# A change to a kernel

A Trainium2 kernel in raw Bass. Each change is traced through the code before it is run; then its result is given, and at the end why.

## The inputs

The reference program's inputs, by name, type and shape:

~~~text
L0_attn_x: float32 [8, 1024, 256]
L0_attn_conv1_w: float32 [1024, 1, 5]
L0_attn_conv1_b: float32 [1024]
L0_attn_conv2_w: float32 [256, 4, 5]
L0_attn_conv2_b: float32 [256]
L0_attn_ln0_g: float32 [256]
L0_attn_ln0_b: float32 [256]
L0_attn_Wq: float32 [4, 256, 256]
L0_attn_bq: float32 [4, 256]
L0_attn_Wk: float32 [4, 256, 256]
L0_attn_bk: float32 [4, 256]
L0_attn_Wv: float32 [4, 256, 256]
L0_attn_bv: float32 [4, 256]
L0_attn_lnA_g: float32 [4, 256]
L0_attn_lnA_b: float32 [4, 256]
L0_attn_W1: float32 [256, 1024]
L0_attn_b1: float32 [1024]
L0_attn_W2: float32 [1024, 256]
L0_attn_b2: float32 [256]
L0_attn_ln2_g: float32 [256]
L0_attn_ln2_b: float32 [256]
L0_ffn_fc1_A: float32 [64, 256, 64]
L0_ffn_fc1_B: float32 [64, 64, 1024]
L0_ffn_fc2_A: float32 [64, 1024, 64]
L0_ffn_fc2_B: float32 [64, 64, 256]
L0_ffn_fc1_logits: float32 [64]
L0_ffn_fc2_logits: float32 [64]
~~~

## The kernel

This version passes the check below. Parts that the changes do not touch are left out, as marked.

~~~python
import concourse.bass as bass
from concourse import mybir
from contextlib import ExitStack
F32 = mybir.dt.float32
F32R = mybir.dt.float32r
I32 = mybir.dt.int32
ALU = mybir.AluOpType
ACT = mybir.ActivationFunctionType
X = mybir.AxisListType.X
P = 128
class Waits:
    def __init__(self, eng):
        self.eng, self.reached = eng, {}
    def wait_ge(self, sem, value):
        if value > self.reached.get(sem, 0):
            self.eng.wait_ge(sem, value)
            self.reached[sem] = value
# ... lines 18 to 22 left out
def flat(t):
    return t[:, :, :].rearrange("p a b -> p (a b)")
def conv_phase(nc, x, bands1, bands2, conv1_b, conv2_b, eye, u0, comp, tri, w_col, picks, prep, keep, d_u0):
    PAIRS, _, width = x.shape
    S = 4
    CP = bands1.shape[1] // (2 * P)
# ... lines 29 to 31 left out
    H = 32 * CP
    ROWS = 4
    HID = 6
    TILES = 2 * MT * S
# ... lines 36 to 38 left out
    ctx = ExitStack()
    with ctx:
        sb = lambda n, s, d=F32: ctx.enter_context(nc.sbuf_tensor(n, s, d))
        pb = lambda n, s: ctx.enter_context(nc.psum_tensor(n, s, F32))
        sem = lambda n: ctx.enter_context(nc.semaphore("conv_" + n))
# ... lines 44 to 46 left out
        bias1 = sb("bias1", [P, CP * ROWS])
        bias2 = sb("bias2", [P, CP])
        identity = keep["identity"]
# ... lines 50 to 86 left out
        def sync(e):
            w = Waits(e)
            def load(q):
                l = q % 2
                for k in range(PARTS):
                    w.wait_ge(s_convT, CP * (q - 2) + (k + 1) * CP // PARTS)
                    cols = slice(k * width // PARTS, (k + 1) * width // PARTS)
                    e.dma_start(flat(xs[l])[:, cols], x[q:q + 1].rearrange("q p n -> (q p) n")[:, cols]).then_inc(d_x[l][k], 16)
# ... lines 95 to 106 left out
            for q in range(PAIRS):
# ... lines 108 to 110 left out
                if q == 0:
                    w.wait_ge(d_h[0], 16)
                    e.dma_start(flat(keep["u_next"]), u0[0:1, :, :].rearrange("a p f -> (a p) f")).then_inc(d_first_u, 16)
# ... lines 114 to 162 left out
        def tensor(e):
# ... lines 164 to 197 left out
            for n in range(STEPS + LAG):
                if n < STEPS:
                    conv1(n)
                if n == 1:
                    rank.tensor(e)
                    w.wait_ge(rank.s_v, rank.ROW + 1)
# ... lines 204 to 209 left out
        def scalar(e):
            w = Waits(e)
            e.dma_start(band1_parts[0], part(bands1)[0]).then_inc(d_band1[0], 16)
            e.dma_start(identity[:, :], eye).then_inc(d_eye, 16)
            e.dma_start(bias1[:, :], conv1_b).then_inc(d_bias1, 16)
            rank.scalar_loads(e)
            e.dma_start(band2_parts[0], part(bands2)[0]).then_inc(d_band2[0], 16)
            e.dma_start(bias2[:, :], conv2_b).then_inc(d_bias2, 16)
            rank.scalar(e)
            for k in range(1, PARTS):
                e.dma_start(band1_parts[k], part(bands1)[k]).then_inc(d_band1[k], 16)
                e.dma_start(band2_parts[k], part(bands2)[k]).then_inc(d_band2[k], 16)
            def gelu(n):
# ... lines 223 to 225 left out
                for j in range(ROWS):
                    w.wait_ge(s_hid, ROWS * n + j + 1)
                    e.activation(hidden[:, r, j, :, 0:G], hid_of(n, j)[:, :].rearrange("p (b g) -> p b g", b=2), ACT.Gelu,
                                 bias=bias1[:, ROWS * cp + j:ROWS * cp + j + 1]).then_inc(s_hidden, 1)
# ... lines 230 to 290 left out
class Rank:
    def __init__(self, nc, ctx, comp, tri, w_col, picks, rows_ps, picks_ps):
        sb = lambda n, s, d=F32: ctx.enter_context(nc.sbuf_tensor(n, s, d))
        self.comp, self.tri, self.w_col, self.picks = comp, tri, w_col, picks
        self.rows_ps, self.picks_ps = rows_ps, picks_ps
        N = self.N = comp["logits"].shape[1] // 2
        K = self.K = picks.shape[1] // 2
        self.row, self.col = sb("logit_row", [N, 2, N]), sb("logit_col", [N, 2])
        self.before, self.index = sb("before", [N, N]), sb("index", [N, 1 + K])
        self.more, self.same = sb("more", [N, 2, N]), sb("same", [N, 2, N])
        self.rank, self.top, self.expo = sb("rank", [N, 2]), sb("top", [N, 2]), sb("expo", [N, 2])
# ... lines 302 to 304 left out
        sem = lambda n: ctx.enter_context(nc.semaphore("rank_" + n))
        self.d_in, self.s_ones, self.s_v, self.s_exp, self.s_mm = (sem(n) for n in ("in", "ones", "v", "exp", "mm"))
    def scalar_loads(self, e):
        e.dma_start(self.row[:, :, :].rearrange("n a b -> n (a b)"),
                    self.comp["logits"].partition_broadcast(self.N)).then_inc(self.d_in, 16)
        e.dma_start(self.col[:, :], self.comp["logit_col"]).then_inc(self.d_in, 16)
        e.dma_start(self.before[:, :], self.tri).then_inc(self.d_in, 16)
        e.dma_start(self.index[:, :], self.comp["index"]).then_inc(self.d_in, 16)
    def scalar(self, e):
        e.wait_ge(self.s_v, self.LESS_TOP)
# ... lines 315 to 318 left out
    def vector(self, e):
# ... lines 320 to 345 left out
        e.tensor_copy(self.picks[:, :], self.picks_ps[0:1, 0:2 * K]).then_inc(v, 1)
# ... lines 347 to 351 left out
        for f in range(2):
            for half in range(2):
                rows = slice(R * half, R * half + R)
                e.tensor_scalar(self.w_col[rows, f, :],
                                self.w_row[rows, f, :].rearrange("p (a two) -> p a two", two=2)[:, :, half],
                                self.inv_sum[rows, f:f + 1], None, ALU.mult).then_inc(v, 1)
    def tensor(self, e):
        K = self.K
        e.wait_ge(self.s_v, self.PLACES)
# ... lines 361 to 364 left out
class Prep:
    def __init__(self, wqkv, gains, shifts, bqk, bv, head_block, w_split, bias_qk, bias_v):
        self.wqkv, self.gains, self.shifts, self.bqk, self.bv, self.head_block = wqkv, gains, shifts, bqk, bv, head_block
        self.w_split, self.bias_qk, self.bias_v = w_split, bias_qk, bias_v
        self.L, self.CB = wqkv.shape[0], 2
        self.N = wqkv.shape[2] // self.CB
        self.H = self.N // 3
    def allocate(self, nc, ctx, ps):
        sb = lambda n, s, d=F32: ctx.enter_context(nc.sbuf_tensor(n, s, d))
        sem = lambda n: ctx.enter_context(nc.semaphore("prep_" + n))
        L, CB, N = self.L, self.CB, self.N
        self.ps = ps
        self.raw = sb("w_raw", [P, L, CB, N])
# ... lines 378 to 384 left out
        self.s_hi, self.s_lo, self.s_bias, self.s_v = sem("hi"), sem("lo"), sem("bias"), sem("v")
    def due(self, n, after):
        return [l for l in range(self.L) if n == 2 + 6 * l + after]
    def sync(self, e):
        for l in range(self.L):
            e.dma_start(self.raw[:, l, :, :].rearrange("p c n -> p (c n)"), self.wqkv[l:l + 1].rearrange(
                "l p n -> (l p) n")).then_inc(self.d_raw[l], 16)
    def scalar_loads(self, e):
        e.dma_start(self.gain[:, :], self.gains).then_inc(self.d_in, 16)
        e.dma_start(flat(self.shift), self.shifts).then_inc(self.d_in, 16)
        e.dma_start(self.qk_in[:, :], self.bqk).then_inc(self.d_in, 16)
        e.dma_start(flat(self.v_in), self.bv).then_inc(self.d_in, 16)
        e.dma_start(self.block[:, :], self.head_block).then_inc(self.d_in, 16)
    def gpsimd(self, e, l):
# ... lines 399 to 402 left out
        for cb in range(self.CB):
            k = l * self.CB + cb
            i = e.tensor_scalar(self.parts[:, 0, cb, :], self.raw[:, l, cb, :], self.gain[:, k:k + 1], None, ALU.mult)
        i.then_inc(self.s_hi, 1)
    def gpsimd_first(self, e, w_first, done):
        e.wait_ge(self.d_out, 16)
        e.dma_start(w_first[:, :, :, :], self.w_split[0:1].rearrange("l p (a c n) -> (l p) a c n", a=2,
                                                                      c=self.CB)).then_inc(done, 16)
    def vector(self, e, l):
        e.wait_ge(self.s_hi, l + 1)
        for cb in range(self.CB):
            k = l * self.CB + cb
            i = e.scalar_tensor_tensor(self.parts[:, 1, cb, :], self.raw[:, l, cb, :], self.gain[:, k:k + 1],
                                       self.parts[:, 0, cb, :].bitcast(F32), ALU.mult, ALU.subtract)
        i.then_inc(self.s_lo, 1)
    def scalar(self, e, l):
        e.wait_ge(self.s_lo, l + 1)
        e.dma_start(self.w_split[l:l + 1].rearrange("l p n -> (l p) n"),
# ... lines 421 to 423 left out
    def tensor(self, e):
        CB, H = self.CB, self.H
        e.wait_ge(self.d_in, 5 * 16)
        for l in range(self.L):
            e.wait_ge(self.d_raw[l], 16)
            for kind in range(2):
                for db in range(CB):
                    at, c = (2 * l + kind) * CB + db, kind * H + db * P
                    for cb in range(CB):
                        e.matmul(self.ps[:, at:at + 1], self.raw[:, l, cb, c:c + P], self.shift[:, l * CB + cb, 0:1],
                                 start=cb == 0, stop=cb == CB - 1)
            for db in range(CB):
                for i in range(4):
                    at, c = 4 * self.L + (l * CB + db) * 32, 2 * H + (2 * i + db) * 32
                    for cb in range(CB):
                        m = e.matmul(self.ps[32 * i:32 * i + 32, at:at + 32], self.shift[:, l * CB + cb, :],
                                     self.raw[:, l, cb, c:c + 32], start=cb == 0, stop=cb == CB - 1)
        m.then_inc(self.s_bias, 1)
    def vector_biases(self, e):
        L = self.L
        e.wait_ge(self.s_bias, 1)
        e.tensor_tensor(self.bias_qk[:, :], self.ps[:, 0:4 * L], self.qk_in[:, :], ALU.add)
        e.tensor_tensor(flat(self.v_in), self.ps[:, 4 * L:4 * L + 64 * L], flat(self.v_in), ALU.add).then_inc(self.s_v, 1)
# ... lines 447 to 453 stand in the diff
    DUOS = TILES // 2
    CB = H // P
    NH = 16
    HD = H // NH
    LANES = 2
    TQ = 512
    QH = T // TQ
    HT = TILES // QH
    GR = 4
    D = P // GR
    UNITS = B * L
    PAIR = LANES * L
    RING = 4
    DEN = T // GR
    ctx = ExitStack()
    with ctx:
        sb = lambda n, s, d=F32: ctx.enter_context(nc.sbuf_tensor(n, s, d))
        pb = lambda n, s: ctx.enter_context(nc.psum_tensor(n, s, F32))
        sem = lambda n: ctx.enter_context(nc.semaphore("att_" + n))
        w_all = [keep["w_first"], sb("w_second", [P, 2, CB, 3 * H], F32R)]
        gain = sb("gain", [P, L * CB])
        shift = sb("shift", [P, L * CB])
        cos_k = sb("cos_k", [P, TILES, H])
        sin_k = sb("sin_k", [P, TILES, H])
        cos_q = sb("cos_q", [P, CB, T])
        sin_q = sb("sin_q", [P, CB, T])
        identity = keep["identity"]
# ... lines 481 to 484 left out
        u_next = keep["u_next"]
        y = [sb(f"yB{s}", [P, TILES, H]) for s in range(LANES)]
        res = [sb(f"res{s}", [P, CB, T]) for s in range(LANES)]
        hT_hi = sb("hT_hi", [P, CB, T], F32R)
        hT_lo = sb("hT_lo", [P, CB, T], F32R)
        gkT = sb("gkT", [P, CB, T])
# ... lines 491 to 493 left out
        gT = sb("gT", [P, CB, T])
        qc = sb("qc", [P, CB, T])
        qs = sb("qs", [P, CB, T])
# ... lines 497 to 511 left out
        minus_half = sb("minus_halfB", [P, HT])
        offset = sb("offset", [P, TILES])
        minus_mean = sb("minus_mean", [P, TILES])
        big = [pb(f"big{i}", [P, 512]) for i in range(GR)]
        ring = [pb(f"ring{i}", [P, 512]) for i in range(RING)]
# ... lines 517 to 523 stand in the diff
        s_ksum, s_km, s_den, s_dens, s_dent, s_z = (sem(n) for n in ("ksum", "km", "den", "dens", "dent", "z"))
        s_kv, s_kvm, s_kvw, s_rot, s_kvr = (sem(n) for n in ("kv", "kvm", "kvw", "rot", "kvr"))
        s_out, s_att, s_back, s_hb, s_scaled, s_y = (sem(n) for n in ("out", "att", "back", "hb", "scaled", "y"))
        s_stats, s_mom, s_var, s_rstd, s_off, s_unit = (sem(n) for n in ("stats", "mom", "var", "rstd", "off", "unit"))
        lane = lambda n: n % LANES
# ... lines 529 to 548 left out
        def ring_empty(n, kind, b):
            k = turn_of(n, kind, b) - RING
            while k >= 0:
                before, i = TURN[k % len(TURN)]
                m = unit_in(k // len(TURN), before)
                if 0 <= m < UNITS:
# ... lines 555 to 558 left out
        def sync(e):
            w = Waits(e)
            def load_u(n):
                w.wait_ge(s_hT, 4 * (n - 1 if lane(n) else n - PAIR + 1) + 4)
                w.wait_ge(d_u0[lane(n)], 16 * (n // PAIR + 1))
                e.dma_start(u_next[:, :, :], rows_of(u_in, batch_of(n))).then_inc(d_un, 16)
            def store(n):
                w.wait_ge(s_unit, 8 * n + 8)
                e.dma_start(rows_of(u_out, batch_of(n)), y[lane(n)][:, :, :]).then_inc(d_sent[lane(n)], 16)
            e.dma_start(shift[:, :], tables["shift_col"]).then_inc(d_consts, 16)
            load_u(1)
            for n in range(UNITS + LANES):
                if n < UNITS and layer(n) == 0 and n >= 1:
                    following = n + 1 if lane(n) == 0 else n + PAIR - 1
                    if following < UNITS:
# ... lines 574 to 584 stand in the diff
                w.wait_ge(s_v, 8 * (i - 1))
                e.dma_start(w_all[i % 2][:, :, :, :], w_split[i % L:i % L + 1].rearrange(
                    "l p (a c n) -> (l p) a c n", a=2, c=CB)).then_inc(d_w[i % 2], 16)
            e.memset(zero[:, :], 0.0)
            e.memset(minus_half[:, :], -0.5)
            e.memset(gelu_shift[:, :], 0.21)
            e.memset(tiny[:, :], 1e-6)
            e.memset(k_sums[:, :, QH:QH + 1], 0.21 * T)
# ... lines 593 to 597 left out
            def rotate_q(n, x, db):
# ... lines 599 to 604 left out
                e.tensor_tensor(to(qc), g, table_q(n, cos_q, db, x), ALU.mult)
                e.tensor_tensor(to(qs), g, table_q(n, sin_q, db, x), ALU.mult).then_inc(s_qr, 1)
# ... lines 607 to 614 left out
            for n in range(UNITS + 1):
                if n < UNITS and lane(n) == 0 and 2 <= n // LANES + 1 < B // LANES * L:
                    load_w(n // LANES + 1)
                if n < UNITS:
# ... lines 619 to 624 left out
                if n < UNITS:
# ... lines 626 to 628 left out
                if n < UNITS:
                    rotate_q(n, 1, 1)
        def tensor(e):
            w = Waits(e)
            def weights(n, col, width):
                i = n // LANES
                w.wait_ge(d_w[i % 2], 16 * ((i + 1) // 2))
                return [[w_all[i % 2][:, a, cb, col:col + width] for a in range(2)] for cb in range(CB)]
            def turn_u(n, x):
                src = u_next if layer(n) == 0 else y[lane(n)]
# ... lines 639 to 642 left out
                for cb in range(CB):
                    bank = big[2 * x + cb]
                    w.wait_ge(s_vs, 4 * (n - 1) + 2 * x + cb + 1)
                    for t in range(HT):
                        m = e.transpose(bank[:, t * P:(t + 1) * P], src[:, tile_at(n, x, t), cb * P:(cb + 1) * P],
                                        identity[:, :])
# ... lines 649 to 658 left out
            def turn_k(n, u):
# ... lines 660 to 662 left out
                for t in range(2):
                    for db in range(CB):
                        m = e.transpose(bank[:, t * H + db * P:t * H + (db + 1) * P],
                                        gkT[:, db, (2 * u + t) * P:(2 * u + t + 1) * P], identity[:, :])
                m.then_inc(s_kt, 1)
            def values(n, u):
# ... lines 669 to 676 left out
                m.then_inc(s_v, 1)
# ... lines 678 to 779 left out
        def scalar(e):
            w = Waits(e)
            for done, dst, src in ((d_cos_k, cos_k, rope["cos_k"]), (d_sin_k, sin_k, rope["sin_k"])):
                e.dma_start(flat(dst), src).then_inc(done, 16)
            e.dma_start(gain[:, :], tables["gains"]).then_inc(d_consts, 16)
            e.dma_start(rot[:, :], tables["rot"]).then_inc(d_consts, 16)
            e.dma_start(flat(kv_mask), tables["kv_mask"]).then_inc(d_consts, 16)
            e.dma_start(flat(mean_mask), tables["mean_mask"]).then_inc(d_consts, 16)
            for done, dst, src in ((d_cos_q, cos_q, rope["cos_q"]), (d_sin_q, sin_q, rope["sin_q"])):
                e.dma_start(flat(dst), src).then_inc(done, 16)
            def split_u(n, x):
                for cb in range(CB):
                    w.wait_ge(s_hT, 4 * n + 2 * x + cb + 1)
                    w.wait_ge(s_v, 4 * (n - 1) + 2 * x + 2)
                    e.activation(hT_hi[:, cb, half(x)], big[2 * x + cb][:, :], ACT.Copy).then_inc(s_hi, 1)
            def gelu_k(n, x):
                for db in range(CB):
                    at = (layer(n) * 2 + 1) * CB + db
# ... lines 798 to 801 left out
                    e.activation(gkT[:, db, half(x)], ring_of(n, "k", 2 * x + db)[:, :], ACT.Gelu,
                                 bias=bias_qk[:, at:at + 1], accum_out=k_sums[:, db, x:x + 1]).then_inc(s_gk, 1)
# ... lines 804 to 810 left out
            def gelu_q(n, x):
                for db in range(CB):
                    at = layer(n) * 2 * CB + db
                    bank = ring_of(n, "q", 2 * x + db)
                    w.wait_ge(s_q, 4 * n + 2 * x + db + 1)
                    e.activation(bank[:, :], bank[:, :], ACT.Gelu, bias=bias_qk[:, at:at + 1]).then_inc(s_gelu, 1)
# ... lines 817 to 820 left out
            def copy_v(n, u):
                w.wait_ge(s_v, 4 * n + u + 1)
# ... lines 823 to 830 left out
            def unit(n, o):
                s, t, x = lane(n), o // 2, o % 2
                at = tile_at(n, x, t)
# ... lines 834 to 869 left out
        def vector(e):
# ... lines 871 to 876 left out
            def keep(n, x):
# ... lines 878 to 884 left out
            def rotate_k(n, u):
                bank, at = ring_of(n, "kt", u), duo_at(n, u)
# ... lines 887 to 893 left out
                e.scalar_tensor_tensor(kc[:, u, :], bank[:, :], 0.21, table(cos_k), ALU.add, ALU.mult)
                e.scalar_tensor_tensor(pairs(kr[:, u, :]), pairs(bank[:, :])[:, :, ::-1], 0.21, pairs(table(sin_k)),
# ... lines 896 to 900 left out
            def scale(n, t):
# ... lines 902 to 904 left out
                if layer(n) == 0:
                    w.wait_ge(d_sent[s], 16 * (n // PAIR))
# ... lines 907 to 914 left out
            def add_h(n, t):
                s = lane(n)
                at = tile_at(n, 0, t)
                step = tile_at(n, 1, t) - at
                two = y[s][:, at:at + step + 1:step, :]
# ... lines 920 to 943 left out
            def key_value(n):
# ... lines 945 to 950 left out
                e.tensor_scalar(kr_sum[:, :], sums[:, :, D], 1.0 / T, None, ALU.mult)
# ... lines 952 to 954 left out
                for db in range(CB):
                    at = (layer(n) * CB + db) * D
                    k = e.scalar_tensor_tensor(kv[:, db, :], bias_v[:, at:at + D], kr_sum[:, db:db + 1], masked[:, db, :],
# ... lines 958 to 964 left out
            for n in range(UNITS + 1):
                if n < UNITS:
# ... lines 967 to 969 left out
                if n < UNITS:
                    keep(n, 0)
# ... lines 972 to 974 left out
                if n < UNITS:
                    keep(n, 1)
# ... lines 977 to 986 left out
                if n < UNITS:
                    invert(n)
        with nc.Block() as block:
            block.sync(sync)
            block.gpsimd(gpsimd)
# ... lines 992 to 998 stand in the diff
    LANES = 2
    TOK = T // LANES
    TILES = TOK // P
    DUOS = TILES // 2
# ... lines 1003 to 1005 left out
    ctx = ExitStack()
    with ctx:
        sb = lambda n, s, d=F32: ctx.enter_context(nc.sbuf_tensor(n, s, d))
        sem = lambda n: ctx.enter_context(nc.semaphore("ffn_" + n))
        split = lambda n, s: (sb(n + "_hi", s, F32R), sb(n + "_lo", s, F32R))
        up = [split("up0", [P, CB, F]), split("up1", [P, CB, F])]
        down = [split("down0", [P, FB, H]), split("down1", [P, FB, H])]
# ... lines 1013 to 1020 left out
        h_rows = u_in.rearrange("b p (m f) -> b m p f", m=LANES)
        pick = lambda a, b, s: a[b:b + 1, s].rearrange("a p f -> (a p) f")
        s_memset, s_w_hi, s_w_lo, s_b1_ps, s_b1, s_b2 = (sem(n) for n in ("memset", "w_hi", "w_lo", "b1_ps", "b1", "b2"))
        h_gain = lambda cb: b1s[:, FB + cb:FB + cb + 1]
        h_shift = lambda cb: b1s[:, FB + CB + cb:FB + CB + cb + 1]
        class first:
            @staticmethod
            def staged(n):
                src = (w1, w2)[n]
                t = (gel[:, :, :].rearrange("p a b -> p (a b)"), x_both[:, :, :, :].rearrange("p s a b -> p (s a b)"))[n]
                return t[:, 0:src.shape[1]]
            @staticmethod
# ... lines 1033 to 1038 stand in the diff
            def gpsimd(e):
                e.memset(minus_half[:, :], -0.5)
                e.memset(zero[:, :].bitcast(F32), 0.0).then_inc(s_memset, 1)
            @staticmethod
            def scalar_loads(e):
                e.dma_start(b1s[:, :], b1).then_inc(d_consts, 16)
                e.dma_start(vec[:, :], rows2.partition_broadcast(P)).then_inc(d_consts, 16)
            @staticmethod
            def scalar(e, n):
                e.wait_ge(d_w[n], 16)
                if n == 0:
                    e.wait_ge(d_consts, 2 * 16)
                    for cb in range(CB):
                        i = e.activation(up[0][0][:, cb, :], first.staged(0)[:, cb * F:(cb + 1) * F], ACT.Copy, scale=h_gain(cb))
                    i.then_inc(s_w_hi, 1)
                else:
                    e.activation(flat(down[0][0]), first.staged(1), ACT.Copy).then_inc(s_w_hi, 1)
            @staticmethod
            def vector(e, n):
                e.wait_ge(s_w_hi, n + 1)
                if n == 0:
                    for cb in range(CB):
                        i = e.scalar_tensor_tensor(up[0][1][:, cb, :], first.staged(0)[:, cb * F:(cb + 1) * F], h_gain(cb),
                                                   up[0][0][:, cb, :].bitcast(F32), ALU.mult, ALU.subtract)
                    i.then_inc(s_w_lo, 1)
                else:
                    e.tensor_tensor(flat(down[0][1]), first.staged(1), flat(down[0][0]).bitcast(F32),
                                    ALU.subtract).then_inc(s_w_lo, 1)
            @staticmethod
            def tensor_bias(e, bank):
                e.wait_ge(d_w[0], 16)
                e.wait_ge(d_consts, 2 * 16)
                for fb in range(FB):
                    for cb in range(CB):
                        m = e.matmul(bank[:, fb:fb + 1], first.staged(0)[:, cb * F + fb * P:cb * F + (fb + 1) * P],
                                     h_shift(cb), start=cb == 0, stop=cb == CB - 1)
                m.then_inc(s_b1_ps, 1)
            @staticmethod
# ... lines 1077 to 1087 stand in the diff
        moments = sb("momentsC", [P, LANES, TILES, 2])
        var_eps = sb("var_epsC", [P, LANES, TILES])
        rstd = sb("rstdC", [P, LANES, TILES])
        turn = [pb(f"turn{i}", [P, TOK]) for i in range(CB)]
        banks = [pb(f"bankC{i}", [P, 512]) for i in range(RING)]
        d_x, d_sent = ([sem(f"{n}{s}") for s in range(LANES)] for n in ("d_x", "d_sent"))
        s_aT_ps, s_aT_hi, s_aT_lo, s_scaled, s_res = (sem(n) for n in ("aT_ps", "aT_hi", "aT_lo", "scaled", "res"))
        s_up, s_gelu, s_act_hi, s_act_lo = sem("up"), sem("gelu"), sem("act_hi"), sem("act_lo")
        s_down, s_y, s_stats, s_mom, s_var, s_rstd = (sem(n) for n in ("down", "y", "stats", "mom", "var", "rstd"))
# ... lines 1097 to 1100 left out
        o_rows = out.rearrange("b (m p s) c -> b m p (s c)", m=LANES, p=P)
# ... lines 1102 to 1108 left out
        bank_of = lambda i, k, s, n: banks[(TAKES * phase(i, k, s) + n) % RING]
        def bank_empty(i, k, s, n):
            p, n = divmod(TAKES * phase(i, k, s) + n - RING, TAKES)
            return (s_gelu, FB * p + n + 1) if n < FB else (s_y, DUOS * p + n - FB + 1)
# ... lines 1113 to 1118 stand in the diff
            def load_x(i):
                w.wait_ge(s_w_lo, 2)
                for s in range(LANES):
                    w.wait_ge(s_sum, LANES * (i - 1) + s + 1)
                    e.dma_start(flat(xs[s]), pick(x_rows, i, s)).then_inc(d_x[s], 16)
# ... lines 1124 to 1130 stand in the diff
                    load_h(i + 1)
                    load_x(i + 1)
                store(i)
            for s in range(LANES):
                w.wait_ge(d_sent[s], 16 * B)
        def tensor(e):
            w = Waits(e)
            def transposes(i, k, s):
# ... lines 1139 to 1142 left out
                src = (hs, x1)[k][s]
                for cb in range(CB):
                    w.wait_ge(s_aT_lo, block_no(i, k, s, cb) - CB + 1)
                    for t in range(TILES):
                        m = e.transpose(turn[cb][:, t * P:(t + 1) * P], src[:, t, cb * P:(cb + 1) * P], identity[:, :])
                    m.then_inc(s_aT_ps, 1)
            def up_product(i, k, s):
# ... lines 1150 to 1152 left out
                for fb in range(FB):
                    f = slice(fb * P, (fb + 1) * P)
                    w.wait_ge(*bank_empty(i, k, s, fb))
                    for cb in range(CB):
                        m = mm3(e, bank_of(i, k, s, fb)[:, :], (up[k][0][:, cb, f], up[k][1][:, cb, f]),
                                (hi[:, cb, :], lo[:, cb, :]), cb == 0, cb == CB - 1)
                    m.then_inc(s_up, 1)
            def down_product(i, k, s):
# ... lines 1161 to 1165 left out
                for fb in range(FB):
                    w.wait_ge(s_act_lo, piece_no(i, k, s, fb) + 1)
                    for u in range(DUOS):
                        bank = bank_of(i, k, s, FB + u)
                        for t in range(2):
                            tok = slice((2 * u + t) * P, (2 * u + t + 1) * P)
                            m = mm3(e, bank[:, t * H:(t + 1) * H], (a_hi[:, fb, tok], a_lo[:, fb, tok]),
                                    (down[k][0][:, fb, :], down[k][1][:, fb, :]), False, fb == FB - 1 and t == 1)
# ... lines 1174 to 1176 left out
            for i in range(B):
# ... lines 1178 to 1186 left out
                if i + 1 < B:
# ... lines 1188 to 1190 left out
        def scalar(e):
# ... lines 1192 to 1207 left out
            for i in range(B):
# ... lines 1209 to 1214 left out
                if i + 1 < B:
# ... lines 1216 to 1248 left out
        def vector(e):
# ... lines 1250 to 1264 left out
            def evict(i, k, s):
                add = (hs, x1)[k][s]
                if k == 0:
                    w.wait_ge(s_res, LANES * i + s + 1)
                    w.wait_ge(d_sent[s], 16 * i)
# ... lines 1270 to 1299 left out
            def apply(i, which, s):
                to, done = (x1[s], s_ln1) if which == 1 else (y[s], s_ln3)
# ... lines 1302 to 1317 left out
            for i in range(B):
# ... lines 1319 to 1332 left out
                if i + 1 < B:
# ... lines 1334 to 1348 left out
            block.vector(vector)
def load_duo(e, comp, picks, f, j, part, to, done):
    src = comp[part + str(f + 1)]
    N, R, K = src.shape[0], src.shape[1], picks.shape[1] // 2
    for half in range(2):
# ... lines 1354 to 1360 stand in the diff
    ctx = ExitStack()
    with ctx:
        sb = lambda n, s, d=F32: ctx.enter_context(nc.sbuf_tensor(n, s, d))
        pb = lambda n, s: ctx.enter_context(nc.psum_tensor(n, s, F32))
        sem = lambda n: ctx.enter_context(nc.semaphore("comp_" + n))
# ... lines 1366 to 1372 stand in the diff
        s_zero, s_hi, s_lo, s_mm = (sem(n) for n in ("zero", "hi", "lo", "mm"))
        s_out_hi, s_out_lo = sem("out_hi"), sem("out_lo")
        duos = [(f, j) for f in range(2) for j in range(DUOS)]
        duo_no = lambda f, j: f * DUOS + j
        A_cols = lambda f: slice(0, D_IN[f])
# ... lines 1378 to 1384 stand in the diff
                if part == "B" and n == 4:
                    first.sync(e)
        def sync(e):
            loads(e, "B", B_cols, d_B)
        def gpsimd(e):
            e.memset(zero[:, :].bitcast(F32), 0.0).then_inc(s_zero, 1)
            first.gpsimd(e)
            loads(e, "A", A_cols, d_A)
        def tensor(e):
            w = Waits(e)
            def multiply(f, j):
                n = duo_no(f, j)
                q = n % SPLIT
                A, B = (hi[:, q, A_cols(f)], lo[:, q, A_cols(f)]), (hi[:, q, B_cols(f)], lo[:, q, B_cols(f)])
                w.wait_ge(s_lo, n + 1)
                width = min(512, D_OUT[f])
                for m in range(D_IN[f] // P):
                    for c in range(D_OUT[f] // width):
                        at = m * D_OUT[f] + c * width
                        closing = j == DUOS - 1 and (at + width) % 512 == 0
                        last = mm3(e, acc[f][at // 512][:, at % 512:at % 512 + width], tuple(t[:, m * P:(m + 1) * P] for t in A),
                                   tuple(t[:, c * width:(c + 1) * width] for t in B), False, closing)
# ... lines 1407 to 1411 left out
            for f, j in duos:
                multiply(f, j)
            w.wait_ge(s_out_lo, 4)
            first.tensor_bias(e, acc[0][0])
        def scalar(e):
            w = Waits(e)
            first.scalar_loads(e)
            def prepare(f, j):
# ... lines 1420 to 1432 stand in the diff
                w.wait_ge(s_mm, DUOS * (f + 1))
                for i in range(4):
                    e.activation(out[:, i * 512:(i + 1) * 512], acc[f][i][:, :], ACT.Copy).then_inc(s_out_hi, 1)
            for f, j in duos:
                prepare(f, j)
                if (f, j) == (0, 10):
                    first.scalar(e, 0)
                if (f, j) == (1, 2):
                    take(0)
                if (f, j) == (1, 6):
                    first.scalar(e, 1)
            take(1)
        def vector(e):
            w = Waits(e)
            def prepare(f, j):
                n = duo_no(f, j)
                r, q = n % RAW, n % SPLIT
                w.wait_ge(s_hi, n + 1)
                a, b = A_cols(f), B_cols(f)
                e.scalar_tensor_tensor(lo[:, q, a], raw[r][:, a], w_col[:, f, j:j + 1], hi[:, q, a].bitcast(F32), ALU.mult,
                                       ALU.subtract)
                e.tensor_tensor(lo[:, q, b], raw[r][:, b], hi[:, q, b].bitcast(F32), ALU.subtract).then_inc(s_lo, 1)
            def take(f):
                out_hi, out_lo = (flat(t) for t in (up, down)[f])
# ... lines 1457 to 1461 left out
            for f, j in duos:
                prepare(f, j)
                if (f, j) == (0, 10):
                    first.vector(e, 0)
                if (f, j) == (1, 2):
                    take(0)
                if (f, j) == (1, 6):
                    first.vector(e, 1)
            take(1)
            first.vector_bias(e, acc[0][0])
# ... lines 1472 to 1477 left out
def build(nc, t):
    comp = {n: t[n] for n in ("logits", "logit_col", "index", "A1", "B1", "A2", "B2")}
    K = comp["index"].shape[1] - 1
    L = t["wqkv"].shape[0]
    B, T, H = t["x"].shape
    with ExitStack() as ctx:
        sb = lambda n, s, d=F32: ctx.enter_context(nc.sbuf_tensor(n, s, d))
        w_col, picks = sb("w_col", [P, 2, K // 2]), sb("picks", [1, 2 * K], I32)
        bias_qk, bias_v = sb("bias_qk", [P, 4 * L]), sb("bias_v", [P, 64 * L])
# ... lines 1487 to 1506 stand in the diff
    x = f("x")
    H = x.shape[2]
    c1, c2 = f("conv1_w"), f("conv2_w")
    d = {"x": x}
    B, T = x.shape[:2]
    CP, pairs = H // 32, B // 2
    xc = x.reshape(pairs, 2, T // 4, 4, CP, 4, 8).transpose(0, 5, 3, 6, 4, 1, 2).reshape(pairs, 128, CP, T // 2)
    d["x_conv"] = np.concatenate([xc[..., -1:], xc], axis=3).reshape(pairs, 128, -1)
    w1 = c1.reshape(CP, 4, 8, 4, 5)
    b1 = np.zeros((4, 4, 8, CP, 2, 4, 8, 4), c1.dtype)
    w2 = c2.reshape(CP, 4, 8, 4, 5)
    b2 = np.zeros((4, 8, 4, CP, 4, 2, 4, 8), c2.dtype)
    for c in range(8):
        for p in range(4):
            for s in range(4):
                for k in range(2):
                    tap = p - s + 4 * k
                    if 0 <= tap < 5:
                        b1[:, p, c, :, k, s, c, :] = w1[:, :, c, :, tap].transpose(1, 0, 2)
                        b2[p, c, :, :, :, k, s, c] = w2[:, :, c, :, tap].transpose(2, 0, 1)
    d["bands1"] = b1.reshape(128, -1)
    d["bands2"] = b2.reshape(128, -1)
    bias1 = f("conv1_b").reshape(H // 8, 32).T
    d["bias1"] = np.ascontiguousarray(np.tile(bias1, (4, 1)))
    bias2 = f("conv2_b").reshape(CP, 4, 1, 8)
    d["bias2"] = np.ascontiguousarray(np.broadcast_to(bias2, (CP, 4, 4, 8)).reshape(CP, 128).T)
    ln_g = np.concatenate([f("ln0_g")[None], f("lnA_g")])
    ln_b = np.concatenate([f("ln0_b")[None], f("lnA_b")])
    L = f("Wq").shape[0]
# ... lines 1536 to 1538 left out
    d["gains"] = np.ascontiguousarray(ln_g[:L].reshape(L * 2, 128).T)
    d["shifts"] = np.ascontiguousarray(np.repeat(ln_b[:L].reshape(L * 2, 128).T[:, :, None], 32, axis=2).reshape(128, -1))
    bqk = np.stack([f("bq")[:, place], f("bk")[:, place]], axis=1)
    d["bqk"] = np.ascontiguousarray(bqk.reshape(L * 4, 128).T)
    bv = f("bv").reshape(L, 4, 1, 2, 32)
    d["bv"] = np.ascontiguousarray(np.broadcast_to(bv, (L, 4, 32, 2, 32)).transpose(1, 2, 0, 3, 4).reshape(128, -1))
    d["shift_col"] = np.ascontiguousarray(ln_b[:L].reshape(L * 2, 128).T)
    inv = (np.float32(1) / np.float32(10000) ** (np.arange(0, H, 2, dtype=np.float32) / np.float32(H))).astype(np.float32)
    angle = np.repeat(np.arange(T, dtype=np.float32)[:, None] * inv[None, :], 2, axis=1).astype(np.float64)
    cos, sin = np.cos(angle).astype(np.float32)[:, place], np.sin(angle).astype(np.float32)[:, place]
    sign = np.tile(np.array([-1, 1], np.float32), H // 2)
    order = lambda a: a.reshape(T // 512, 128, 4, H).transpose(0, 2, 1, 3)
    rows = lambda a: np.ascontiguousarray(order(a).reshape(T // 128, 128, H).transpose(1, 0, 2).reshape(128, -1))
    cols = lambda a: np.ascontiguousarray(order(a).reshape(T, H).T.reshape(2, 128, T).transpose(1, 0, 2).reshape(128, -1))
    d["cos_k"], d["sin_k"] = rows(cos), rows(sin * sign)
    d["cos_q"], d["sin_q"] = cols(cos), cols(sin)
# ... lines 1555 to 1560 left out
    d["kv_mask"] = np.tile(same / np.float32(T), (1, 2))
    d["head_block"] = np.tile(same, (1, 2))
    head = 4 * (p // 32)[:, None] + 2 * np.arange(2)[None, :] + (p % 32 // 16)[:, None]
    d["mean_mask"] = ((head[:, :, None] == np.arange(32)).astype(np.float32) / np.float32(T)).reshape(128, -1)
    d["w1"] = np.ascontiguousarray(f("W1").reshape(2, 128, 4 * H).transpose(1, 0, 2).reshape(128, 8 * H))
    d["w2"] = np.ascontiguousarray(f("W2").reshape(8, 128, H).transpose(1, 0, 2).reshape(128, 8 * H))
    d["b1"] = np.ascontiguousarray(np.concatenate([f("b1"), ln_g[L], ln_b[L]]).reshape(12, 128).T)
    d["rows2"] = np.concatenate([f("b2"), f("ln2_g"), f("ln2_b"), ln_g[L], ln_b[L]])[None, :]
    g = lambda n: np.ascontiguousarray(inputs["L0_ffn_" + n])
    d["A1"], d["A2"] = (np.ascontiguousarray(g(n).transpose(0, 2, 1)) for n in ("fc1_A", "fc2_A"))
    d["B1"], d["B2"] = g("fc1_B"), g("fc2_B")
    logits = np.stack([g("fc1_logits"), g("fc2_logits")])
    d["logits"], d["logit_col"] = logits.reshape(1, -1), np.ascontiguousarray(logits.T)
    n = np.arange(64, dtype=np.float32)
    d["index"] = np.concatenate([n[:, None], np.tile(n[None, :32], (64, 1))], axis=1)
    d["tri"] = (n[None, :] < n[:, None]).astype(np.float32)
    d["eye"] = np.eye(128, dtype=np.float32)
    return d
def kernel(**inputs):
# ... lines 1580 to 1585 left out
    for name, a in layout(inputs).items():
        arrays[f"in_{name}"] = a
        t[name] = nc.dram_tensor(f"in_{name}", a.shape, _mybir.dt.from_np(a.dtype), kind="ExternalInput").ap()
    shape = inputs["L0_attn_x"].shape
    t["out"] = nc.dram_tensor("out_0", shape, _mybir.dt.float32, kind="ExternalOutput").ap()
    rows = (shape[0], 128, shape[1] * shape[2] // 128)
    t["u0"] = nc.dram_tensor("u0", rows, _mybir.dt.float32, kind="Internal").ap()
    t["w_split"] = nc.dram_tensor("w_split", (*t["wqkv"].shape[:2], 2 * t["wqkv"].shape[2]), _mybir.dt.float32,
                                  kind="Internal").ap()
    t["u4"] = nc.dram_tensor("u4", rows, _mybir.dt.float32, kind="Internal").ap()
# ... lines 1596 to 1598 left out
~~~

## The check

Each version is built for the chip and then run in the instruction-level simulator with its race detector on. The run must end, and the outputs must be finite and agree with the reference within bounds. A version can fail by a data race, a semaphore race, a deadlock, NaN or inf, wrong values, a read of memory that it has not written, or a refusal by the build. The simulator fills memory that was never written with NaN and refuses most reads of bytes that still belong to an earlier tile. The race detector takes semaphore waits and drains, with what follows from them, as order. Queue order serves between TensorE's matmuls and transposes, except in the row-tile case below; on another engine it does not order a compute instruction's write after an earlier compute instruction's read, whatever the distance. It also counts as data races, when nothing orders them, two engines on one PSUM bank and 32-partition quadrant, reads included; two matmuls from different row tiles of one tiling mode into one bank and quadrant; and two Pool instructions in which different Q7 cores both read or both write the same 16 partitions, the cores being counted from each operand's start partition. A wait on an engine's compute instruction covers its earlier compute instructions. Most reads of SBUF or PSUM bytes last written under another tensor's name are refused, padding included.

## Change 1, to the kernel above

~~~diff
--- before.py
+++ after.py
@@ -447,7 +447,7 @@
         e.wait_ge(self.s_v, 1)
         e.tensor_tensor(self.bias_v[:, :].rearrange("p (l n) -> p l n", l=L), self.v_in[:, :, :],
                         self.block[:, :].unsqueeze(1).broadcast_to([P, L, 64]), ALU.mult)
-def attention_phase(nc, u_in, u_out, T, H, w_split, rope, tables, bias_qk, bias_v, keep, d_u0, prefetch):
+def attention_phase(nc, u_in, u_out, T, H, w_split, rope, tables, bias_qk, bias_v, keep, d_u0, d_u4, prefetch):
     B = u_in.shape[0]
     L = w_split.shape[0]
     TILES = T // P
@@ -517,7 +517,7 @@
         d_un, d_cos_k, d_sin_k, d_cos_q, d_sin_q, d_consts = (
             sem(n) for n in ("d_un", "d_cos_k", "d_sin_k", "d_cos_q", "d_sin_q", "d_consts"))
         d_w = [sem(f"d_w{r}") for r in range(2)]
-        d_sent = [sem(f"d_sent{s}") for s in range(LANES)]
+        d_sent = d_u4
         s_memset, s_hT, s_hi, s_lo, s_res = (sem(n) for n in ("memset", "hT", "hi", "lo", "res"))
         s_k, s_gk, s_kt, s_ks, s_kr = (sem(n) for n in ("k", "gk", "kt", "ks", "kr"))
         s_q, s_gelu, s_gq, s_qr, s_v, s_vs = (sem(n) for n in ("q", "gelu", "gq", "qr", "v", "vs"))
@@ -574,11 +574,10 @@
                         load_u(following)
                 if n == UNITS - 1:
                     w.wait_ge(s_hT, 4 * (UNITS - PAIR + 1) + 4)
+                    w.wait_ge(s_v, 4 * (UNITS - LANES))
                     prefetch(e)
                 if n >= LANES and layer(n - LANES) == L - 1:
                     store(n - LANES)
-            for s in range(LANES):
-                w.wait_ge(d_sent[s], 16 * (B // LANES))
         def gpsimd(e):
             w = Waits(e)
             def load_w(i):
@@ -992,7 +991,7 @@
             block.tensor(tensor)
             block.scalar(scalar)
             block.vector(vector)
-def ffn_phase(nc, x, u_in, out, w1, b1, w2, rows2, comp, identity, w_col, picks, duo0, d_duo0):
+def ffn_phase(nc, x, u_in, out, w1, b1, w2, rows2, comp, identity, w_col, picks, early, d_early, d_u4, x1_at, y_at):
     B, T, H = x.shape
     F = w1.shape[1] // (H // P)
     CB, FB = H // P, F // P
@@ -1033,6 +1032,7 @@
             def sync(e):
                 e.dma_start(first.staged(0), w1).then_inc(d_w[0], 16)
                 e.dma_start(first.staged(1), w2).then_inc(d_w[1], 16)
+                e.wait_ge(d_u4[0], 16)
                 for s in range(LANES):
                     e.dma_start(flat(hs[s]), pick(h_rows, 0, s)).then_inc(d_h[s], 16)
             @staticmethod
@@ -1077,11 +1077,11 @@
             def vector_bias(e, bank):
                 e.wait_ge(s_b1_ps, 1)
                 e.tensor_tensor(b1s[:, 0:FB], bank[:, 0:FB], b1s[:, 0:FB], ALU.add).then_inc(s_b1, 1)
-        compose_phase(nc, up[1], down[1], comp, w_col, picks, first, duo0, d_duo0)
+        compose_phase(nc, up[1], down[1], comp, w_col, picks, first, early, d_early)
         pb = lambda n, s: ctx.enter_context(nc.psum_tensor(n, s, F32))
         xs = [x_both[:, s, :, :] for s in range(LANES)]
-        y = [sb(f"yC{s}", [P, TILES, H]) for s in range(LANES)]
-        x1 = [sb(f"x1{s}", [P, TILES, H]) for s in range(LANES)]
+        y, x1 = ([at[:, s * TILES * H:(s + 1) * TILES * H].rearrange("p (t c) -> p t c", c=H) for s in range(LANES)]
+                 for at in (y_at, x1_at))
         aT = [split(f"aT{s}", [P, CB, TOK]) for s in range(LANES)]
         act = [split(f"act{s}", [P, FB, TOK]) for s in range(LANES)]
         stats = sb("statsC", [P, LANES, TILES, 6])
@@ -1113,6 +1113,7 @@
         def sync(e):
             w = Waits(e)
             def load_h(i):
+                w.wait_ge(d_u4[i % 2], 16 * (i // 2 + 1))
                 for s in range(LANES):
                     w.wait_ge(s_y, duo_no(i - 1, 0, s, DUOS))
                     e.dma_start(flat(hs[s]), pick(h_rows, i, s)).then_inc(d_h[s], 16)
@@ -1124,7 +1125,7 @@
             def store(i):
                 for s in range(LANES):
                     w.wait_ge(s_ln3, LANES * TILES * i + TILES * (s + 1))
-                    e.dma_start(pick(o_rows, i, s), flat(y[s])).then_inc(d_sent[s], 16)
+                    e.dma_start(pick(o_rows, i, s), y[s].rearrange("p t c -> p (t c)")).then_inc(d_sent[s], 16)
             load_x(0)
             for i in range(B):
                 if i + 1 < B:
@@ -1354,7 +1355,7 @@
         at = f * K + 2 * j + half
         chosen = e.value_load(picks[0:1, at:at + 1], min_val=0, max_val=N - 1)
         e.dma_start(to[R * half:R * half + R, :], src[bass.ds(chosen, 1)].rearrange("a r n -> (a r) n")).then_inc(done, 16)
-def compose_phase(nc, up, down, comp, w_col, picks, first, duo0, d_duo0):
+def compose_phase(nc, up, down, comp, w_col, picks, first, early, d_early):
     K = picks.shape[1] // 2
     DUOS = K // 2
     RAW, SPLIT = 4, 3
@@ -1366,7 +1367,7 @@
         D_IN, D_OUT = [comp[n].shape[2] for n in ("A1", "A2")], [comp[n].shape[2] for n in ("B1", "B2")]
         WIDTH = D_IN[0] + D_OUT[0]
         zero = sb("zero", [P, 512], F32R)
-        raw = [duo0] + [sb(f"raw{i}", [P, WIDTH]) for i in range(1, RAW)]
+        raw = early + [sb("raw3", [P, WIDTH])]
         hi, lo = sb("duo_hi", [P, SPLIT, WIDTH], F32R), sb("duo_lo", [P, SPLIT, WIDTH], F32R)
         acc = [[pb(f"acc{f}{i}", [P, 512]) for i in range(4)] for f in range(2)]
         d_A, d_B = ([sem(f"{n}{r}") for r in range(RAW)] for n in ("d_A", "d_B"))
@@ -1378,7 +1379,7 @@
         B_cols = lambda f: slice(D_IN[f], WIDTH)
         def loads(e, part, cols, done):
             w = Waits(e)
-            for f, j in duos[1:]:
+            for f, j in duos[len(early):]:
                 n = duo_no(f, j)
                 w.wait_ge(s_lo, n - RAW + 1)
                 load_duo(e, comp, picks, f, j, part, raw[n % RAW][:, cols(f)], done[n % RAW])
@@ -1420,13 +1421,12 @@
                 n = duo_no(f, j)
                 r, q = n % RAW, n % SPLIT
                 w.wait_ge(s_mm, n - SPLIT + 1)
-                if n == 0:
-                    w.wait_ge(d_duo0, 4 * 16)
-                else:
-                    w.wait_ge(d_A[r], 32 * (n // RAW + (r > 0)))
+                if n < len(early):
+                    w.wait_ge(d_early[n], 4 * 16)
+                later = n // RAW + (r >= len(early))
+                w.wait_ge(d_A[r], 32 * later)
                 e.activation(hi[:, q, A_cols(f)], raw[r][:, A_cols(f)], ACT.Copy, scale=w_col[:, f, j:j + 1])
-                if n:
-                    w.wait_ge(d_B[r], 32 * (n // RAW + (r > 0)))
+                w.wait_ge(d_B[r], 32 * later)
                 e.activation(hi[:, q, B_cols(f)], raw[r][:, B_cols(f)], ACT.Copy).then_inc(s_hi, 1)
             def take(f):
                 out = flat((up, down)[f][0])
@@ -1487,20 +1487,26 @@
         identity = sb("identity", [P, P])
         d_u0 = [ctx.enter_context(nc.semaphore(f"d_u0_{b}")) for b in range(2)]
         prep = Prep(t["wqkv"], t["gains"], t["shifts"], t["bqk"], t["bv"], t["head_block"], t["w_split"], bias_qk, bias_v)
-        u_next, d_duo0 = sb("u_next", [P, T // P, H]), ctx.enter_context(nc.semaphore("d_duo0"))
+        u_next = sb("u_next", [P, T // P, H])
+        with nc.sbuf_tensor("w_first", [P, 2, 2, 3 * H], F32R) as w_first:
+            pass
+        w_flat = sb("w_flat", [P, 4 * 3 * H])
+        d_u4 = [ctx.enter_context(nc.semaphore(f"d_u4_{s}")) for s in range(2)]
         A_width = comp["A1"].shape[2]
-        duo0 = flat(u_next)[:, 0:A_width + comp["B1"].shape[2]]
+        width = A_width + comp["B1"].shape[2]
+        early = [flat(u_next)[:, 0:width], w_flat[:, 0:width], w_flat[:, width:2 * width]]
+        d_early = [ctx.enter_context(nc.semaphore(f"d_early{j}")) for j in range(3)]
         def prefetch(e):
-            load_duo(e, comp, picks, 0, 0, "A", duo0[:, 0:A_width], d_duo0)
-            load_duo(e, comp, picks, 0, 0, "B", duo0[:, A_width:], d_duo0)
-        with nc.sbuf_tensor("w_first", [P, 2, 2, 3 * H], F32R) as w_first:
-            keep = {"identity": identity, "w_first": w_first, "u_next": u_next}
-            conv_phase(nc, t["x_conv"], t["bands1"], t["bands2"], t["bias1"], t["bias2"], t["eye"], t["u0"], comp, t["tri"],
-                       w_col, picks, prep, keep, d_u0)
-            attention_phase(nc, t["u0"], t["u4"], T, H, t["w_split"], {n: t[n] for n in ("cos_k", "sin_k", "cos_q", "sin_q")},
-                            t, bias_qk, bias_v, keep, d_u0, prefetch)
-        ffn_phase(nc, t["x"], t["u4"], t["out"], t["w1"], t["b1"], t["w2"], t["rows2"], comp, identity, w_col, picks, duo0,
-                  d_duo0)
+            for j in range(3):
+                load_duo(e, comp, picks, 0, j, "A", early[j][:, 0:A_width], d_early[j])
+                load_duo(e, comp, picks, 0, j, "B", early[j][:, A_width:], d_early[j])
+        keep = {"identity": identity, "w_first": w_first, "u_next": u_next}
+        conv_phase(nc, t["x_conv"], t["bands1"], t["bands2"], t["bias1"], t["bias2"], t["eye"], t["u0"], comp, t["tri"],
+                   w_col, picks, prep, keep, d_u0)
+        attention_phase(nc, t["u0"], t["u4"], T, H, t["w_split"], {n: t[n] for n in ("cos_k", "sin_k", "cos_q", "sin_q")},
+                        t, bias_qk, bias_v, keep, d_u0, d_u4, prefetch)
+        ffn_phase(nc, t["x"], t["u4"], t["out"], t["w1"], t["b1"], t["w2"], t["rows2"], comp, identity, w_col, picks,
+                  early, d_early, d_u4, flat(u_next), w_flat)
 def layout(inputs):
     import numpy as np
     f = lambda n: np.ascontiguousarray(inputs["L0_attn_" + n])
~~~

### Trace

1. Hunks in order.
 - `attention_phase` gains `d_u4`; `d_sent = d_u4` moves those two semaphores to the outer scope.
 - Attention sync gains `w.wait_ge(s_v, 4 * (UNITS - LANES))` before `prefetch(e)`, and loses the closing waits on `d_sent[s]`.
 - `first.sync` and `load_h` gain waits on `d_u4`.
 - FFN `y` and `x1` become views of `w_flat` and `u_next`; `store` uses the rearranged view.
 - Compose takes three early duos in `raw[0..2]`; `loads` starts at duo 3; the scalar waits change.
 - `build` allocates `w_first`, closes it, and puts `w_flat` after it; `prefetch` fills three duos, counted on `d_early`.

2. Sizes. `layout` gives H = 256 and F = 1024 (W1 as 2 x 128 by 4H). HT = 4 tiles with QH = 2 fits T = 1024. `u_next` is 8*256 = 2048 floats. `w_flat` is 12*256 = 3072 floats, as many bytes as `w_first`. `width` is 256 + 1024 = 1280, so `early[1]` is 0:1280 and `early[2]` is 1280:2560. `y` and `x1` need 2*4*256 = 2048 floats each. All views fit.

3. Does the prefetch overwrite weights in use? The name `u4` points to L = 4; take B = 4 as the example: UNITS = 16, PAIR = 8. `w_all[i % 2]` with i = n // 2 puts i = 6 (units 12, 13) in `w_first` and i = 7 in `w_second`. The new wait is s_v >= 56, four per unit, so units 0 to 13. `load_w(i)` waits `8 * (i - 1)`; for a hypothetical i = 8 that is also 56. The last actual load is i = 7, into the other buffer. TensorE had waited on `d_w[0]` for the i = 6 load before reading, so that write is ordered too. Whether another weight product follows `values` in a unit lies in omitted lines.

4. Can that wait block? It stands at n = 15. Store(14) and store(15) come at n = 16 and 17; units 12 and 13 are in layer 2 and need no later sync action. Store(6) and store(7) were issued at n = 8 and 9. No cycle appears. For `u_next`, the last load is unit 9, and s_hT >= 4*9 + 4 = 40 covers its transposes.

5. Names. `w_first` bytes are written and read as `w_first` until step 3's point; afterwards they are written and read as `w_flat`. Both early duos write all of 0:2560 before the scalar reads them. FFN writes `x1` and `y` before its transposes, statistics and stores need them, under the names `u_next` and `w_flat`. Whether the builder objects to a handle whose scope has closed is not shown by any printed line.

6. Compose counts. Duos 0, 1, 2: `d_early[n]` reaches 4*16 from A and B with two halves each; `later` = 0. Duo 3: r = 3, later = 0 + 1, 32 on `d_A[3]` from its two DMAs. Duo 4: r = 0, later = 1, the first in-phase load of slot 0. Duo 7: r = 3, later = 2. The reload of slot 0 for duo 4 waits s_lo >= 1, which follows s_hi >= 1, so both readers of the early data are done. `first.sync` at n == 4 is still reached.

7. Semaphore values of `d_u4`. Could the wait at 16 be met by a mixture of stores? The vector's `w.wait_ge(d_sent[s], 16 * (n // PAIR))` at unit 8 demands 16 before batch 2's results exist, and store(14) waits `s_unit` after that. The increments are thus ordered for each lane. `load_h(2)` waits for 32, batch 2. The DRAM reads of u4 each have their wait.

8. The removed waits had a second job: they held the phase open until store(14) and store(15) had finished reading `yB0` and `yB1`. Both tensors live in the attention scope, which ends at once, and FFN allocates from the same base, just after `w_flat`. Where do they lie? From that base, attention places w_second 12288 B, gain and shift 32 B each, and four tables of 8192 B: 45120 B. Then the small tables rot 512, kv_mask 256 and mean_mask 256, assuming they fall in the omitted lines, give about 46144. So `yB0` is roughly 46144 to 54336 and `yB1` 54336 to 62528.

9. FFN places `up` first: four tensors of 2*1024*4 = 8192 B, 0 to 32768. Then `down`: down0 hi 32768, down0 lo 40960, down1 hi 49152, down1 lo 57344 to 65536. So down0 lo, down1 hi and down1 lo lie over `yB0` and `yB1`. A shift of a few hundred bytes from omitted tables does not change that.

10. Who writes them, and after what? `first.vector(e, 1)` writes `down[0][1]` after `s_w_hi`, reached from `d_w[1]`. `take(1)` writes down1 after `s_mm` and later `s_out_hi`. Their chains contain `d_w`, `d_consts`, `d_early`, `d_A`, `d_B`. The only `d_u4` wait in the compose phase is `e.wait_ge(d_u4[0], 16)`, which for B = 4 was met by store(6) long before; lane 1 is not waited on there at all. With B = 2 it would cover store(6), still leaving `yB1`'s store open. Full counts are asked only in `load_h`, after compose's writes.

11. Does queue position help? The w1 and w2 loads follow the stores on the sync queue. The Trainium skill's DMA page says completion is not FIFO per issuing engine and names the completion semaphore as the author's ordering. It also says a strongly ordered increment follows earlier writes from that SDMA engine, so full-width loads on the same 16 engines make a late store unlikely in practice. The check, however, takes semaphore waits and drains; a drain concerns an engine going idle, and no printed line makes it wait for DMA data. The store's read is therefore unordered with the later writes.

12. Remaining places. `y[s].rearrange("p t c -> p (t c)")` is a contiguous 2D view. `x1` as a transpose source is fp32 in SBUF, as before. FFN space drops by `yC`, `x1` and two raws (26624 B) against 12288 for `w_flat`.

13. Weighing: the prefetch guard, counts and views hold. The open place is the final store out of `yB0`/`yB1` against writes of the `down` tensors over those bytes, with no semaphore wait between. The forecast is a data race; a pass remains possible if DMA order on the queue, or an omitted line, counts as order.

Verdict before the run: it fails with a data race (chance of passing: 36 in 100).

### Result

The version passed the check. It also gave the right result on a Trainium2 chip.

## Why change 1 passed

A near version was refused by the build:

~~~text
AssertionError: ran out of SBUF while allocating tensor act1_lo (dt.float32r[128, 8, 512]); need 16384B, have 9024B (base=220320, top=229344)
  line 1506, in build: ffn_phase(nc, t["x"], t["u4"], t["out"], t["w1"], t["b1"], t["w2"], t["rows2"], comp, identity, w_col, picks,
  line 1086, in ffn_phase: act = [split(f"act{s}", [P, FB, TOK]) for s in range(LANES)]
  line 1009, in <lambda>: split = lambda n, s: (sb(n + "_hi", s, F32R), sb(n + "_lo", s, F32R))
  line 1007, in <lambda>: sb = lambda n, s, d=F32: ctx.enter_context(nc.sbuf_tensor(n, s, d))
~~~

From that version to this one (the hunks that bear on the fault; 2 others are left out):

~~~diff
--- before.py
+++ after.py
@@ -992,5 +992,5 @@
             block.scalar(scalar)
             block.vector(vector)
-def ffn_phase(nc, x, u_in, out, w1, b1, w2, rows2, comp, identity, w_col, picks, early, d_early, d_u4):
+def ffn_phase(nc, x, u_in, out, w1, b1, w2, rows2, comp, identity, w_col, picks, early, d_early, d_u4, x1_at, y_at):
     B, T, H = x.shape
     F = w1.shape[1] // (H // P)
@@ -1081,6 +1081,6 @@
         pb = lambda n, s: ctx.enter_context(nc.psum_tensor(n, s, F32))
         xs = [x_both[:, s, :, :] for s in range(LANES)]
-        y = [sb(f"yC{s}", [P, TILES, H]) for s in range(LANES)]
-        x1 = [sb(f"x1{s}", [P, TILES, H]) for s in range(LANES)]
+        y, x1 = ([at[:, s * TILES * H:(s + 1) * TILES * H].rearrange("p (t c) -> p t c", c=H) for s in range(LANES)]
+                 for at in (y_at, x1_at))
         aT = [split(f"aT{s}", [P, CB, TOK]) for s in range(LANES)]
         act = [split(f"act{s}", [P, FB, TOK]) for s in range(LANES)]
@@ -1505,5 +1507,5 @@
                         t, bias_qk, bias_v, keep, d_u0, d_u4, prefetch)
         ffn_phase(nc, t["x"], t["u4"], t["out"], t["w1"], t["b1"], t["w2"], t["rows2"], comp, identity, w_col, picks,
-                  early, d_early, d_u4)
+                  early, d_early, d_u4, flat(u_next), w_flat)
 def layout(inputs):
     import numpy as np
~~~

Space is the sharpest place. In the near version `act1_lo` needs 16384 B and 9024 B remain, so 7360 B are missing. There `yC0`, `yC1`, `x10` and `x11` were allocated separately, four times 4*256*4 = 4096 B. The lines `y, x1 = ([at[:, s * TILES * H:(s + 1) * TILES * H]...` place `x1` in `u_next` and `y` in `w_flat`, which frees 16384 B and leaves 9024 B after `act1_lo`. The printed statistics tensors need 320 B of that. The early duos there are already consumed when FFN first writes `x1` and `y`.

The stores whose closing waits were removed also hold. They only read `yB0` and `yB1`. `first.sync` later issues the w1 and w2 loads on the same queue, and the scalar waits for `d_w[n]` before `down[0]` is written; `take(1)` comes later still. The deciding rule is on the Trainium skill's DMA page: within one queue of one SDMA engine, a later descriptor's completion means an earlier one has finished reading. Stores and loads each span 128 partitions, hence all 16 engines. That the race detector credits exactly this is likely, not shown; the near version was refused while building and tests none of it.

The trace in hindsight. Step 11 went wrong: "The store's read is therefore unordered with the later writes." It took the page's statement that completion is not FIFO and the rule for writes, and applied them to a read. The same page says that completion of a later descriptor guarantees earlier reads on that queue and engine. The chain was printed: `store` on sync, then `e.dma_start(first.staged(1), w2).then_inc(d_w[1], 16)` on sync, then `e.wait_ge(d_w[n], 16)` before the writes to `down[0]`. Step 10 even listed `d_w` and drew nothing from it.

Step 12 adds 26624 B from two different moments. The two raws, 10240 B, belong to `compose_phase`, while `yC` and `x1` came only after it. At compose the change adds 12288 - 10240 = 2048 B; at `act` it saves 16384 - 12288 = 4096 B. The step saw the smaller footprint but not that the views are what let `act1_lo` fit. The wait, count and name checks of steps 3 to 7 stand.

To carry over. When a store's completion wait is removed and its SBUF source is reused, check whether a later DMA on the same queue and the same engines is waited on before the overwrite: that covers the store's read. Add up space separately at each moment when different tensors are live.
